# A change to a kernel

A Trainium2 kernel in raw Bass. Each change is traced through the code before it is run; then its result is given, and at the end why.

## The inputs

The reference program's inputs, by name, type and shape:

~~~text
L0_attn_a_x: float32 [32, 512, 256]
L0_attn_a_Wc_down: float32 [256, 128]
L0_attn_a_Wq_up: float32 [128, 256]
L0_attn_a_Wkv_up: float32 [128, 32]
L0_attn_a_Wc_proj: float32 [256, 256]
L0_attn_b_Wq: float32 [256, 256]
L0_attn_b_Wk: float32 [256, 256]
L0_attn_b_Wv: float32 [256, 256]
L0_attn_b_Wo: float32 [256, 256]
L0_ffn_wf: float32 [256, 256]
L0_ffn_uf: float32 [256, 256]
L0_ffn_bf: float32 [256]
L0_ffn_wi: float32 [256, 256]
L0_ffn_ui: float32 [256, 256]
L0_ffn_bi: float32 [256]
L0_ffn_wc: float32 [256, 256]
L0_ffn_uc: float32 [256, 256]
L0_ffn_bc: float32 [256]
L0_ffn_wo: float32 [256, 256]
L0_ffn_uo: float32 [256, 256]
L0_ffn_bo: float32 [256]
L0_ffn_in_c: float32 [256]
~~~

## The kernel

This version passes the check below. Parts that the changes do not touch are left out, as marked.

~~~python
from contextlib import ExitStack
from concourse import mybir
ALU = mybir.AluOpType
ACT = mybir.ActivationFunctionType
AX = mybir.AxisListType
F32 = mybir.dt.float32
F32R = mybir.dt.float32r
BF16 = mybir.dt.bfloat16
I32 = mybir.dt.int32
P = 128
NB = 32
T = 512
C = 256
KC = C // P
TB = T // P
H = 16
D = C // H
# ... lines 18 to 29 stand in the diff
W_KV = 14
NW = 15
# ... lines 32 to 45 stand in the diff
VW = D + 1
GW = 3 * VW + 32
LN_OPS = TB + 3 + 3 + 1 + 1 + TB
# ... lines 49 to 80 stand in the diff
UNIT_OF = {"q0": 0, "q1": 1, "kv": 2, "k0": 2, "k1": 3}
BIAS = ["b0", "b1"]
# ... lines 83 to 90 left out
for _ph in "AB":
    _all = [use for u in sorted(EVENTS[_ph]) for use in EVENTS[_ph][u]]
    STRETCHES += [(_ph + "pro0", 1, EARLY[_ph] + LATE[_ph]), (_ph + "pro1", 1, EARLY[_ph] + MAX0),
                  (_ph + "first", 1, [use for use in _all if use not in LAST]),
                  (_ph + "body", NB - 1, _all),
                  (_ph + "last", 1, LAST), (_ph + "bias", 1, BIAS)]
STRETCHES.append(("C", NB // XC, OUTC))
ROUNDS = {"E": (NB + 2, 0), "L": (NB + 1, 0), "A": (NB, 0), "M": (NB, UH), "V": (NB, 3)}
# ... lines 99 to 108 stand in the diff
    "c_sum": ("A", 6, 6), "c_new": ("A", 1, 1), "c_low": ("A", 1, 1),
    "max_full": ("M", UA, UA), "max_taken": ("M", UA, UA),
}
def freed(u, buffers):
    return u - buffers + 1 if u >= buffers else max(v for v in range(UA) if v % buffers == u) + 1 - UA
# ... lines 114 to 119 left out
class Pass:
    def __init__(self, name):
        self.name = name
        self.shared = name == "A"
        self.split = SPLIT[name]
        self.first = steps(name, *LAST, "move3")
        self.all = steps(name)
    def round(self, use, b):
        if use in LAST:
            return b - 1
        if use in EARLY[self.name]:
            return b + 2
        return b if use in ["y0", "y1", "y2", "move3"] + MAX1 else b + 1
    def val(self, sem, n, k):
        kind, ra, rb = RATES[sem]
# ... lines 135 to 139 left out
class Work:
    def __init__(self, key, it=0):
        self.order, self.start, self.base, self.it = ORDER[key] + (it,)
    def slot(self, use):
        return (self.start + self.order.index(use)) % 2
    def count(self, slot, k):
        return self.it * (len(self.order) // 2) + (self.base[slot] + k)
    def nth(self, use):
        return self.order.index(use) // 2
# ... lines 149 to 156 left out
def build(nc, x, wts, cols, bo_rows, out):
    ctx = ExitStack()
    with ctx:
        def sb(name, shape, dt=F32):
            return ctx.enter_context(nc.sbuf_tensor(name, shape, dt))
        def sem(name):
# ... lines 163 to 169 stand in the diff
        wh = sb("wh", [P, W_COLS], F32R)
        wl = sb("wl", [P, W_COLS], F32R)
        x_in = sb("x_in", [P, TB, C])
        x_res = sb("x_res", [P, TB, C])
        xn = sb("xn", [P, TB, C])
        xT_h = sb("xT_h", [P, KC, T], F32R)
# ... lines 176 to 185 stand in the diff
        y_raw = sb("y_raw", [P, 2, T])
        tok = sb("tok", [P, TB, C])
        tT_h = sb("tT_h", [P, KC, T], F32R)
        tT_l = sb("tT_l", [P, KC, T], F32R)
        x_new = sb("x_new", [P, TB, C])
        gate = sb("gate", [P, 3, KC, T])
        cell = sb("cell", [P, KC, T])
        c_h = sb("c_h", [P, KC, T], F32R)
        c_l = sb("c_l", [P, KC, T], F32R)
# ... lines 195 to 201 stand in the diff
        power = sb("power", [P, TB])
        ident = sb("ident", [P, P])
        ident_b = sb("ident_b", [P, P], BF16)
        neg_mask = sb("neg_mask", [P, P], BF16)
        tick = sb("tick", [1, 1 + P_BUFS])
        col = sb("col", [P, 8])
        bo_sb = sb("bo_sb", [P, C])
        ps_exp = ctx.enter_context(nc.psum_tensor("ps_exp", [P, EXP_BANKS, 512], F32))
        ps_max = ctx.enter_context(nc.psum_tensor("ps_max", [P, MAX_BANKS, 512], F32))
        ps_y = ctx.enter_context(nc.psum_tensor("ps_y", [P, 512], F32))
        ps_w = ctx.enter_context(nc.psum_tensor("ps_w", [P, 2, 512], F32))
        S = {name: sem(name) for name in RATES}
        work_full = [sem(f"work_full{i}") for i in range(2)]
        work_free = [sem(f"work_free{i}") for i in range(2)]
        zeroed, consts, ident_cast = sem("zeroed"), sem("consts"), sem("ident_cast")
        w_raw = [sem(f"w_raw{i}") for i in range(6)]
        w_high, w_low = sem("w_high"), sem("w_low")
        small_loaded, col_half = sem("small_loaded"), sem("col_half")
        c_start = sem("c_start")
        c_loaded = [sem(f"c_loaded{i}") for i in range(XC)]
        ln_c = sem("ln_c")
        high_c, tanh_c, sum_c = sem("high_c"), sem("tanh_c"), sem("sum_c")
        out_stored = [sem(f"out_stored{i}") for i in range(XC)]
# ... lines 225 to 231 stand in the diff
        block = ctx.enter_context(nc.Block())
        def wait(eng, ph, name, n, k):
            value = ph.val(name, n, k)
            if isinstance(value, int) and value <= 0:
                return
            eng.wait_ge(S[name], value)
        def wait_full(eng, w, use):
            eng.wait_ge(work_full[w.slot(use)], w.count(w.slot(use), w.nth(use) + 1))
        def wait_read(eng, w, *uses, bank_of=None):
            need = {}
            for use in uses:
                if bank_of and w.order.index(use) > w.order.index(bank_of):
                    need = {slot: max(need.get(slot, 0), 0) for slot in range(2)}
                    continue
                need[w.slot(use)] = max(need.get(w.slot(use), 0), w.nth(use) + 1)
            if bank_of:
                need[w.slot(bank_of)] = max(need.get(w.slot(bank_of), 0), w.nth(bank_of))
            for slot, k in need.items():
                value = w.count(slot, k)
# ... lines 251 to 259 stand in the diff
        def _(sp):
            sp.dma_start(col[:, :], cols).then_inc(small_loaded, 16)
            sp.dma_start(bo_sb[:, :], bo_rows).then_inc(small_loaded, 16)
            for i in range(NW):
                if i >= 6:
                    sp.wait_ge(w_low, i - 5)
                sp.dma_start(gate[:, (i % 6) // 2, i % 2, :], wts[i]).then_inc(w_raw[i % 6], 16)
            def load(ph, b):
                sp.dma_start(x_in[:, :, :], (x_v if ph.shared else x1_v)[b]).then_inc(S["x_loaded"], 16)
            def load_residual(ph, b):
                if not ph.shared:
                    wait(sp, ph, "x2_stored", b, 16)
                sp.dma_start(x_res[:, :, :], (x_v if ph.shared else x1_v)[b]).then_inc(S["xres_loaded"], 16)
# ... lines 273 to 302 stand in the diff
            def attention(ph, b, w, first=False, last=False):
                wait(sp, ph, "ln_x", b + 1, LN_OPS)
                if not ph.shared:
# ... lines 306 to 308 left out
                wait(sp, ph, "scores_full", b, 0)
                stack_half(ph, b, 1)
# ... lines 311 to 318 stand in the diff
                if not ph.shared and not last:
                    store_x2(ph, b + 2)
                max_rows(ph, b + 1, 0, w, MAX0)
            for ph in (pass_a, pass_b):
# ... lines 323 to 325 left out
                for n in range(2):
                    load(ph, n)
                    if not ph.shared:
# ... lines 329 to 336 stand in the diff
                            wait(sp, ph, "ln_x2", 0, LN_OPS)
                            wait(sp, ph, "x2_stored", 0, 16)
                max_rows(ph, 0, 0, Work(ph.name + "pro1"), MAX0)
                attention(ph, 0, Work(ph.name + "first"), first=True)
# ... lines 341 to 345 left out
            wait(sp, pass_b, "x_stored", NB - 1, 16)
            wait(sp, pass_b, "ln_x2", NB + 1, LN_OPS)
            wait(sp, pass_b, "ln_a", NB - 1, LN_OPS)
            wait(sp, pass_b, "y_copied", NB - 1, 4)
            wait_read(sp, Work("Bbias"), *BIAS)
            for i in range(XC):
                sp.dma_start(x_c[i], x3_v[i]).then_inc(c_loaded[i], 16)
            def store_c(t, last=False):
                for i in range(XC):
                    sp.wait_ge(sum_c, 2 * XC * t + (2 * i + 2))
                    sp.dma_start(out_v[XC * t + i], x_c[i]).then_inc(out_stored[i], 16)
                    if not last:
                        sp.wait_ge(out_stored[i], 16 * t + 16)
                        sp.dma_start(x_c[i], x3_v[XC * t + (XC + i)]).then_inc(c_loaded[i], 16)
            with sp.Fori(0, NB // XC - 1) as t:
                store_c(t)
            store_c(NB // XC - 1, last=True)
# ... lines 363 to 371 stand in the diff
            pool.memset(ident[:, :], 0.0).then_inc(zeroed, 1)
            pool.memset(neg_mask[:, :], 0.0).then_inc(zeroed, 1)
            pool.memset(tick[:, :], 0.0)
# ... lines 375 to 395 stand in the diff
                wait(pool, ph, "exp_done", t, u + 1)
                at = 1 + u % P_BUFS
                pool.tensor_tensor(tick[:, at:at + 1], tick[:, 0:1], tick[:, 0:1], ALU.mult)
                pr = probs[:, u % P_BUFS, 0:n * width].rearrange("p (h n) -> p h n", h=n)[:, :, 0:P]
# ... lines 400 to 407 left out
            def attention(ph, b, table):
                for u in range(UA):
                    mask(ph, b, u)
# ... lines 411 to 425 stand in the diff
                with pool.Fori(0, NB - 1) as t:
                    attention(ph, t + 1, ph.all)
                rstd_of(ph, NB - 1, "post")
# ... lines 429 to 442 left out
        def _(act):
            act.wait_ge(small_loaded, 32)
            act.activation(col[:, 0:4], col[:, 0:4], ACT.Copy, scale=0.5).then_inc(col_half, 1)
            act.activation(col[:, 6:8], col[:, 6:8], ACT.Copy, scale=2.0).then_inc(col_half, 1)
            act.wait_ge(col_half, 2)
            def copy_high(ph, w, use, dst, name):
                wait_full(act, w, use)
                act.activation(dst, ps_w[:, w.slot(use), :], ACT.Copy).then_inc(S[name], 1)
            def first_part(ph, n, w, use):
                unit = UNIT_OF[use]
                wait(act, ph, f"written{unit % 2}", n, 0)
                wait_full(act, w, use)
                if use == "kv":
# ... lines 456 to 465 stand in the diff
                    wait(act, ph, "v_moved", n, 0)
                wait_full(act, w, use)
                bank = ps_w[:, w.slot(use), :]
                if ph.shared:
                    src, dst = bank[:, 0:2 * P].rearrange("p (b n) -> p b n", b=2)[:, :, D:2 * D], \
                        v_next[:, 2 * i:2 * i + 2, 0, :]
                else:
                    src, dst = bank, v_next[:, 2 * i:2 * i + 2, :, :].rearrange("p b h d -> p (b h d)")
                ins = act.activation(dst, src, ACT.Copy)
# ... lines 475 to 481 stand in the diff
            def exps(ph, t, u):
                heads, _, width = EXP_UNITS[u % NU]
                used = len(heads) * width
                wait(act, ph, "pv_done", t, quads_freed(u, P_BUFS))
                wait(act, ph, "scores_full", t, u + 1)
                act.activation(probs[:, u % P_BUFS, 0:used], ps_exp[:, u % EXP_BANKS, 0:used], ACT.Exp)\
                    .then_inc(S["exp_done"], 1)
            def copy_y(ph, t, g):
                wait(act, ph, "pv_done", t, NQ * (g + 1))
                act.activation(y_raw[:, g % 2, :], ps_y[:, :], ACT.Copy).then_inc(S["y_copied"], 1)
            def gates(ph, n, w, use):
                m, g = divmod(int(use[1]), 3)
                wait_full(act, w, use)
                act.activation(gate[:, g, m, :], ps_w[:, w.slot(use), :], ACT.Tanh,
                               bias=col[:, 2 * g + m:2 * g + m + 1], scale=0.5 if g < 2 else 1.0)\
                    .then_inc(work_free[w.slot(use)], 1)
            def step(ph, b, w, use):
# ... lines 499 to 505 left out
                elif use == "lat":
                    copy_high(ph, w, use, lat_h[:, :], "high_l")
                elif use[1] == "T":
                    copy_high(ph, w, use, tT_h[:, int(use[-1]), :], "high_a")
                elif use[0] == "h":
# ... lines 511 to 518 stand in the diff
                    values(ph, n, w, use)
                elif use[0] == "m":
                    max_high(ph, n, w, use)
                elif use[0] == "g":
# ... lines 523 to 560 left out
        def _(dve):
            for i in range(NW):
                dve.wait_ge(w_raw[i % 6], 16 * (i // 6 + 1))
                raw = gate[:, (i % 6) // 2, i % 2, :]
                cut = slice(512 * i, min(512 * i + 512, W_COLS))
                raw = raw[:, 0:cut.stop - cut.start]
# ... lines 567 to 573 stand in the diff
            def first_state(n):
                done = 4 * n
                dve.memset(cell[:, :, :], 0.0).then_inc(c_start, 1)
# ... lines 577 to 586 left out
            def token_sums(src, s, first=0, end=TB):
                for b in range(first, end):
                    dve.bn_stats(stats[:, b, :], src[:, b, :]).then_inc(s, 1)
# ... lines 590 to 603 left out
            def norm_apply(src, dst, s, count):
                mean, y = ln_t[:, 3, :], ln_t[:, 2, :]
                dve.wait_ge(s, count(TB + 8))
                for b in range(TB):
                    dve.tensor_scalar(dst[:, b, :], src[:, b, :], mean[:, b:b + 1], y[:, b:b + 1],
                                      ALU.subtract, ALU.mult).then_inc(s, 1)
            def low(ph, w, use, dst, high, name, n, k):
                wait(dve, ph, name, n, k)
                dve.tensor_tensor(dst, ps_w[:, w.slot(use), :], high.bitcast(F32), ALU.subtract)\
                    .then_inc(work_free[w.slot(use)], 1)
            def take_max(ph, n, half, u):
                heads, qb, width = MAX_UNITS[u % NU]
                h0 = 8 * half + 4 * (u // NU) + heads[0]
                k = len(heads)
                wait(dve, ph, "max_full", n, half * UH + u + 1)
                dve.tensor_reduce(neg_max[:, qb, h0:h0 + k],
                                  ps_max[:, u % MAX_BANKS, 0:k * width].rearrange("p (h n) -> p h n", h=k),
                                  AX.X, ALU.max, negate=True).then_inc(S["max_taken"], 1)
            def max_low(ph, n, w, use):
# ... lines 623 to 629 stand in the diff
                norm_sums(S["ln_x"], lambda k: ph.val("ln_x", n, k))
            def add_bias(ph, n, w, use, first):
                i = int(use[1])
                if i == 0 and not first:
                    wait(dve, ph, "x_stored", n - 2, 0)
                wait_full(dve, w, use)
                dve.tensor_tensor(x_new[:, 2 * i:2 * i + 2, :].rearrange("p b c -> p (b c)"),
                                  ps_w[:, w.slot(use), :],
                                  c_bias[:, 2 * i:2 * i + 2, :].rearrange("p b c -> p (b c)"), ALU.add)\
                    .then_inc(work_free[w.slot(use)], 1)
            def ln_x2(ph, n):
# ... lines 641 to 646 left out
                token_sums(x_in, S["ln_x2"])
                norm_sums(S["ln_x2"], lambda k: ph.val("ln_x2", n, k))
# ... lines 649 to 657 stand in the diff
                if g == 0:
                    wait_read(dve, w, "v0", "v1")
                wait(dve, ph, "pv_done", n, NQ * (g + 1) - NQ * GROUPS)
                heads = 1 if ph.shared else 4
                src = v_next[:, :, 0:1, :] if ph.shared else v_next[:, :, 4 * g:4 * g + heads, :]
                dve.tensor_copy(v_heads[g][:, :, 0:heads, 0:D], src).then_inc(S["v_moved"], 1)
            def normalise(ph, t, w, g):
                use = f"y{g}"
                wait_full(dve, w, use)
                bank = ps_w[:, w.slot(use), :].rearrange("p (b j d) -> p b j d", b=TB, j=4)
                dve.reciprocal(inv[:, g % 2, :, :], bank[:, :, :, D]).then_inc(S["inv_sum"], 1)
                wait(dve, ph, "inv_sum", t, g + 1)
                dve.tensor_tensor(tok[:, :, 64 * g:64 * g + 64].rearrange("p b (j d) -> p b j d", d=D),
                                  bank[:, :, :, 0:D], inv[:, g % 2, :, :].unsqueeze(3).to_broadcast([P, TB, 4, D]),
                                  ALU.mult).then_inc(work_free[w.slot(use)], 1)
            def post(ph, n, w):
# ... lines 674 to 746 left out
            for ph in (pass_a, pass_b):
# ... lines 748 to 766 left out
                for i in range(2):
                    use = BIAS[i]
                    wait_full(dve, w, use)
                    for b in range(2):
                        ins = dve.tensor_tensor(c_bias[:, 2 * i + b, :], ps_w[:, w.slot(use), b * C:(b + 1) * C],
# ... lines 772 to 782 left out
            def out_c(t, w, last=False):
                for i in range(XC):
                    for k in range(KC):
                        use = f"cT{i}{k}"
                        dve.wait_ge(high_c, 2 * XC * t + (2 * i + k + 1))
                        dve.tensor_tensor(turned_c[i % 2][1][:, k, :], ps_w[:, w.slot(use), :],
                                          turned_c[i % 2][0][:, k, :].bitcast(F32), ALU.subtract)\
                            .then_inc(work_free[w.slot(use)], 1)
                    if not (last and i == XC - 1):
                        norm_ahead(t, i + 1)
                    for half in range(2):
                        use = f"ch{i}{half}"
                        wait_full(dve, w, use)
                        dve.tensor_tensor(h_c[i][:, 2 * half:2 * half + 2, :],
                                          ps_w[:, w.slot(use), :].rearrange("p (b c) -> p b c", c=C),
                                          c_bias[:, 2 * half:2 * half + 2, :], ALU.add)\
                            .then_inc(work_free[w.slot(use)], 1)
            norm_ahead(0, 0)
            with dve.Fori(0, NB // XC - 1) as t:
                out_c(t, Work("C", t))
# ... lines 803 to 809 stand in the diff
                n = 3 * len(terms)
                i = 0
                for lh, ll, rh, rl in terms:
                    for a, b in ((lh, rh), (lh, rl), (ll, rh)):
                        ins = pe.matmul(dst, a, b, start=first and i == 0, stop=last and i == n - 1)
# ... lines 815 to 819 left out
            def filled(ins, w, use):
                ins.then_inc(work_full[w.slot(use)], 1)
            def turn(w, use, src, k, *made):
                bank = claim(w, use, *made)
                for b in range(TB):
                    ins = pe.transpose(bank[:, b * P:(b + 1) * P], src[:, b, k * P:(k + 1) * P], ident[:, :])
                filled(ins, w, use)
            def by_token(w, use, i, hi, lo, tile, *made):
                bank = claim(w, use, *made)
                for b in range(2):
                    blk = slice((2 * i + b) * P, (2 * i + b + 1) * P)
                    ins = exact(bank[:, b * C:(b + 1) * C],
# ... lines 832 to 838 left out
            def parts_of_x(ph, n, w, use):
                if ph.shared:
# ... lines 841 to 843 left out
                    if use == "lat":
                        bank = claim(w, use, *made)
                        ins = exact(bank, [(wh[:, cut + k * P:cut + (k + 1) * P], wl[:, cut + k * P:cut + (k + 1) * P],
                                            xT_h[:, k, :], xT_l[:, k, :]) for k in range(KC)])
                    else:
                        bank = claim(w, use, *made)
                        ins = exact(bank, [(wh[:, cut:cut + P], wl[:, cut:cut + P],
                                            lat_h[:, :], lat_l[:, :])])
                else:
                    bank = claim(w, use, "x2T0", "x2T1")
                    ins = by_width(w, use, int(use[1]), W_BQ if use[0] == "q" else W_BK, xT_h, xT_l, bank)
                filled(ins, w, use)
            def values(ph, n, w, use):
                i = int(use[1])
                if ph.shared:
                    wait(pe, ph, "kv_copied", n, 1)
                    bank = claim(w, use)
                    for b in range(2):
                        blk = slice((2 * i + b) * P, (2 * i + b + 1) * P)
                        ins = pe.transpose(bank[:, b * P:(b + 1) * P], kv_sb[:, blk], ident[:, :])
                    filled(ins, w, use)
# ... lines 865 to 881 stand in the diff
                bank = claim(w, use)
                for b in range(2):
                    ins = pe.transpose(bank[0:8, b * P:(b + 1) * P],
# ... lines 885 to 902 stand in the diff
                g, q = u // NU, QUAD_END[u % NU]
# ... lines 904 to 907 left out
                for unit in QUADS[q]:
                    heads, kb, width = EXP_UNITS[unit]
                    at = (g * NU + unit) % P_BUFS
                    for i, j in enumerate(heads):
                        v = 0 if ph.shared else VW * j
                        ins = pe.matmul(ps_y[32 * j:32 * j + 32, T - width:T], v_sb[:, kb, g, v:v + 32],
                                        probs[:, at, i * width:(i + 1) * width],
                                        start=(kb == 0), stop=(kb == TB - 1))
                ins.then_inc(S["pv_done"], 1)
            def turn_y(ph, t, w, g):
                use = f"y{g}"
                wait(pe, ph, "y_copied", t, g + 1)
                bank = claim(w, use)
                for b in range(TB):
                    ins = pe.transpose(bank[:, b * P:(b + 1) * P], y_raw[:, g % 2, b * P:(b + 1) * P], ident[:, :])
# ... lines 923 to 1009 left out
    def get(name):
        return np.asarray(inputs["L0_" + name])
# ... lines 1012 to 1018 left out
    for at, name in ((W_F, "ffn_wf"), (U_F, "ffn_uf"), (W_I, "ffn_wi"), (U_I, "ffn_ui"), (W_G, "ffn_wc"),
                     (U_G, "ffn_uc"), (W_O, "ffn_wo"), (U_O, "ffn_uo"), (W_BQ, "attn_b_Wq"), (W_BK, "attn_b_Wk"),
                     (W_BV, "attn_b_Wv"), (W_BO, "attn_b_Wo")):
# ... lines 1022 to 1037 left out
~~~

## The check

Each version is built for the chip and then run in the instruction-level simulator with its race detector on. The run must end, and the outputs must be finite and agree with the reference within bounds. A version can fail by a data race, a semaphore race, a deadlock, NaN or inf, wrong values, a read of memory that it has not written, or a refusal by the build. The simulator fills memory that was never written with NaN and refuses most reads of bytes that still belong to an earlier tile. The race detector takes semaphore waits and drains, with what follows from them, as order. Queue order serves between TensorE's matmuls and transposes, except in the row-tile case below; on another engine it does not order a compute instruction's write after an earlier compute instruction's read, whatever the distance. It also counts as data races, when nothing orders them, two engines on one PSUM bank and 32-partition quadrant, reads included; two matmuls from different row tiles of one tiling mode into one bank and quadrant; and two Pool instructions in which different Q7 cores both read or both write the same 16 partitions, the cores being counted from each operand's start partition. A wait on an engine's compute instruction covers its earlier compute instructions. Most reads of SBUF or PSUM bytes last written under another tensor's name are refused, padding included.

## Change 1, to the kernel above

~~~diff
--- before.py
+++ after.py
@@ -18,12 +18,12 @@
 SCALE = 0.25
 EPS = 1e-5
 NEG = -1e30
-Q_PARTS = (0, 1, 2, 0, 1, 0)
-K_PARTS = (2, 1, 0, 1, 0, 0)
-Q_RUNS = ((0, 0, 3), (3, 0, 2), (5, 0, 1))
-K_RUNS = ((0, 0, 3), (3, 1, 2), (5, 2, 1))
-ROWS = D * len(Q_PARTS)
+Q_RUNS = ((0, 0, 1), (1, 0, 2))
+K_RUNS = ((0, 0, 2), (2, 0, 1))
+ROWS = D * 3
 STACK = ROWS + 2
+SIDE = P // 2
+SIDES = (0, 1)
 W_DOWN_Q, W_PROJ = 0, 1
 W_F, U_F, W_I, U_I, W_G, U_G, W_O, U_O = range(2, 10)
 W_BQ, W_BK, W_BV, W_BO = range(10, 14)
@@ -32,14 +32,14 @@
 W_COLS = (NW - 1) * 512 + P
 GATES = ((W_F, U_F), (W_I, U_I), (W_G, U_G))
 EXP_UNITS = [((j,), 0, 512) for j in range(4)] + [((j,), 1, 384) for j in range(4)] + \
-            [((0, 1), 2, 256), ((2, 3), 2, 256), ((0, 1, 2, 3), 3, 128)]
+            [((0, 2), 2, 256), ((1, 3), 2, 256), ((0, 2), 3, 128), ((1, 3), 3, 128)]
 MAX_UNITS = [((j,), 3, 512) for j in range(4)] + [((j,), 2, 384) for j in range(4)] + \
-            [((0, 1), 1, 256), ((2, 3), 1, 256), ((0, 1, 2, 3), 0, 128)]
+            [((0, 2), 1, 256), ((1, 3), 1, 256), ((0, 2), 0, 128), ((1, 3), 0, 128)]
 NU = len(EXP_UNITS)
 UA = 4 * NU
 UH = 2 * NU
 EXP_BANKS, MAX_BANKS, P_BUFS, PV_LAG = 3, 2, 8, 3
-QUADS = [(0, 1, 2, 3), (4, 5, 6, 7), (8, 9), (10,)]
+QUADS = [(0, 1, 2, 3), (4, 5, 6, 7), (8, 9), (10, 11)]
 NQ = len(QUADS)
 GROUPS = 4
 QUAD_END = {units[-1]: q for q, units in enumerate(QUADS)}
@@ -49,32 +49,31 @@
 LN_COUNT = {"lnx": "ln_x", "ln2": "ln_x2", "post": "ln_a"}
 MAX0, MAX1 = ["m00", "m01"], ["m10", "m11"]
 EVENTS = {
-    "A": {0: ["lat"], 2: ["q0"], 4: ["q0+", "y3", "move3"], 5: ["kv"], 6: ["kv+", "yT0", "yT1"],
-          8: ["o0", "o1", "post"], 9: ["v0"], 10: ["v1"], 11: ["q1"], 12: ["q1+", "post+"], 13: ["sT0", "sT1"],
-          16: ["g0-", "g0", "y0"], 18: ["move0"], 19: MAX1, 20: ["g1-", "g1", "lnx"], 23: ["g2-"],
-          24: ["g2", "lnx+", "y1"], 26: ["move1"], 29: ["g3-", "g3", "c0"], 31: ["g4-", "g4"],
-          35: ["g5-", "g5"], 36: ["y2", "move2"], 38: MAX0, 39: ["xT0", "xT1"], 41: ["c1", "state"]},
-    "B": {0: ["x2T0", "x2T1"], 2: ["q0"], 4: ["q0+", "y3", "move3", "k0"], 6: ["k0+", "yT0"], 7: ["yT1", "q1"],
-          8: ["q1+", "o0", "o1", "post"], 9: ["v0"], 10: ["v1"], 13: ["post+", "k1"],
-          14: ["k1+", "sT0", "sT1"], 16: ["g0-"], 17: ["y0", "move0", "g0"], 19: MAX1, 20: ["g1-"],
-          21: ["g1", "lnx"], 23: ["g2-"], 24: ["g2", "lnx+"], 25: ["xT0", "xT1"], 26: ["y1", "move1"],
-          27: ["h0", "h1"], 28: ["c0"], 29: ["g3-", "ln2"], 30: ["g3"], 31: ["g4-", "g4", "ln2+"],
-          37: ["y2", "move2"], 38: MAX0, 39: ["g5-", "g5"], 41: ["c1"], 42: ["state"]},
+    "A": {0: ["lat"], 2: ["q0"], 4: ["y3", "move3"], 5: ["kv"], 7: ["yT0", "yT1"], 9: ["o0", "o1", "post"],
+          10: ["v0"], 11: ["v1"], 12: ["q1"], 13: ["post+"], 14: ["sT0", "sT1"], 17: ["g0-", "g0", "y0"],
+          20: ["move0"], 21: [*MAX1], 22: ["g1-", "g1", "lnx"], 25: ["g2-"], 26: ["g2", "lnx+", "y1"], 28: ["move1"],
+          32: ["g3-", "g3", "c0"], 34: ["g4-", "g4"], 38: ["g5-", "g5"], 39: ["y2", "move2"], 41: [*MAX0],
+          43: ["xT0", "xT1"], 45: ["c1", "state"]},
+    "B": {0: ["x2T0", "x2T1"], 2: ["q0"], 4: ["y3", "move3", "k0"], 7: ["yT0"], 8: ["yT1", "q1"],
+          9: ["o0", "o1", "post"], 10: ["v0"], 11: ["v1"], 14: ["post+", "k1"], 15: ["sT0", "sT1"], 17: ["g0-"],
+          19: ["y0", "move0", "g0"], 21: [*MAX1], 22: ["g1-"], 23: ["g1", "lnx"], 25: ["g2-"], 26: ["g2", "lnx+"],
+          27: ["xT0", "xT1"], 28: ["y1", "move1"], 29: ["h0", "h1"], 31: ["c0"], 32: ["g3-", "ln2"], 33: ["g3"],
+          34: ["g4-", "g4", "ln2+"], 40: ["y2", "move2"], 41: [*MAX0], 43: ["g5-", "g5"], 45: ["c1"], 46: ["state"]},
 }
 MAX_SLOTS = {
-    "A": {5: 2, 6: 3, 7: 1, 8: 2, 10: 1, 11: 1, 13: 2, 14: 3, 15: 1, 16: 2, 17: 2, 18: 2, 25: 1, 26: 1,
-          27: 2, 28: 3, 29: 2, 30: 2, 31: 2, 32: 2, 33: 2, 34: 2, 35: 2, 36: 1},
-    "B": {4: 2, 6: 2, 7: 2, 8: 2, 10: 1, 11: 1, 12: 1, 13: 1, 14: 2, 16: 1, 17: 3, 18: 4, 25: 1, 26: 2,
-          27: 2, 28: 2, 29: 2, 30: 1, 33: 1, 34: 3, 35: 3, 36: 4, 37: 1},
+    "A": {5: 1, 6: 1, 7: 1, 9: 1, 11: 1, 13: 1, 15: 1, 16: 1, 17: 1, 18: 1, 19: 1, 20: 1,
+          27: 1, 28: 1, 29: 1, 30: 1, 31: 1, 32: 1, 33: 1, 34: 1, 35: 1, 36: 1, 37: 1, 38: 1},
+    "B": {4: 1, 6: 1, 7: 1, 8: 1, 10: 1, 12: 1, 14: 1, 16: 1, 17: 1, 18: 1, 19: 1, 20: 1,
+          27: 1, 28: 1, 29: 1, 30: 1, 31: 1, 32: 1, 36: 1, 37: 1, 38: 1, 39: 2, 40: 1},
 }
 def max_units(name, slot):
-    first = sum(k for s, k in MAX_SLOTS[name].items() if s < slot)
-    return [(1, i) if i < UH else (0, i - UH) for i in range(first, first + MAX_SLOTS[name].get(slot, 0))]
+    first = sum(2 * k for s, k in MAX_SLOTS[name].items() if s < slot)
+    return [(1, i) if i < UH else (0, i - UH) for i in range(first, first + 2 * MAX_SLOTS[name].get(slot, 0))]
 LAST = ["y3", "yT0", "yT1", "o0", "o1", "post", "post+", "sT0", "sT1", "g0-", "g0", "g1-", "g1", "g2-", "g2",
         "c0", "g3-", "g3", "g4-", "g4", "g5-", "g5", "c1", "state"]
 EARLY = {"A": ["lnx", "lnx+", "xT0", "xT1"], "B": ["lnx", "lnx+", "xT0", "xT1", "h0", "h1", "ln2", "ln2+"]}
-LATE = {"A": ["lat", "q0", "q0+", "kv", "kv+", "v0", "v1", "q1", "q1+"],
-        "B": ["x2T0", "x2T1", "q0", "q0+", "k0", "k0+", "q1", "q1+", "v0", "v1", "k1", "k1+"]}
+LATE = {"A": ["lat", "q0", "kv", "v0", "v1", "q1"],
+        "B": ["x2T0", "x2T1", "q0", "k0", "q1", "v0", "v1", "k1"]}
 MOVES = ["move0", "move1", "move2", "move3"]
 NOT_ON_ACT = MOVES + ["c0", "c1", "state"] + [use + more for use in LN_COUNT for more in ("", "+")]
 SPLIT = {"A": ["q0", "kv", "q1"], "B": ["q0", "k0", "q1", "k1"]}
@@ -99,10 +98,10 @@
 RATES = {
     "x_loaded": ("E", 16, 16), "ln_x": ("E", LN_OPS, LN_OPS), "ln_x2": ("E", 0, LN_OPS),
     "high_e": ("E", 2, 2), "h_tanh": ("E", 0, 2), "x2_sum": ("E", 0, 2), "x2_stored": ("A", 0, 16),
-    "high_l": ("L", 1, 2), "part1": ("L", 3, 4), "part2": ("L", 3, 4), "part3": ("L", 3, 4),
+    "high_l": ("L", 1, 2), "part1": ("L", 3, 4),
     "kv_copied": ("L", 1, 0),
-    "written0": ("L", 96, 96), "written1": ("L", 48, 96), "stacked0": ("L", 96, 96), "stacked1": ("A", 96, 96),
-    "m_high0": ("L", 2, 2), "m_high1": ("A", 2, 2), "m_loaded0": ("L", 32, 32), "m_loaded1": ("A", 32, 32),
+    "written0": ("L", 64, 64), "written1": ("L", 32, 64), "stacked0": ("L", 128, 128), "stacked1": ("A", 128, 128),
+    "m_high0": ("L", 2, 2), "m_high1": ("A", 2, 2), "m_loaded0": ("L", 64, 64), "m_loaded1": ("A", 64, 64),
     "scores_full": ("A", UA, UA), "exp_done": ("A", UA, UA), "masked": ("A", UA, UA), "pv_done": ("A", GROUPS * NQ, GROUPS * NQ),
     "y_copied": ("A", 4, 4), "inv_sum": ("A", 4, 4), "high_a": ("A", 4, 4), "v_moved": ("V", 4, 4),
     "xres_loaded": ("A", 16, 16), "x_stored": ("A", 16, 16), "ln_a": ("A", LN_OPS, LN_OPS),
@@ -163,7 +162,7 @@
             return ctx.enter_context(nc.semaphore(name))
         x1_dram = nc.dram_tensor("x1_dram", (NB, T, C), F32, kind="Internal").ap()
         x3_dram = nc.dram_tensor("x3_dram", (NB, T, C), F32, kind="Internal").ap()
-        scratch = nc.dram_tensor("scratch", (2, 2, 3, D, 8, T), BF16, kind="Internal").ap()
+        scratch = nc.dram_tensor("scratch", (2, 2, 2, D, 8, T), F32R, kind="Internal").ap()
         def tokens(a):
             return a.rearrange("b (t p) c -> b p t c", p=P)
         x_v, x1_v, x3_v, out_v = tokens(x), tokens(x1_dram), tokens(x3_dram), tokens(out)
@@ -176,10 +175,9 @@
         xT_l = sb("xT_l", [P, KC, T], F32R)
         lat_h = sb("lat_h", [P, T], F32R)
         lat_l = sb("lat_l", [P, T], F32R)
-        parts = sb("parts", [P, 4, 3, T], BF16)
-        rest = sb("rest", [P, 2, T])
-        qs = sb("qs", [P, H, T], BF16)
-        ks = sb("ks", [P, H, T], BF16)
+        parts = sb("parts", [P, 4, 2, T], F32R)
+        qs = sb("qs", [P, H // 2, T], F32R)
+        ks = sb("ks", [P, H // 2, T], F32R)
         v_next = sb("v_next", [P, TB, H, D])
         v_sb = sb("v_sb", [P, TB, GROUPS, GW])
         probs = sb("probs", [P, P_BUFS, 512])
@@ -195,7 +193,8 @@
         c_bias = sb("c_bias", [P, TB, C])
         kv_sb = c_bias[:, 0:2, :].rearrange("p b c -> p (b c)")
         neg_max = sb("neg_max", [P, TB, H])
-        m_part = [sb(f"m_part{i}", [8, 2, T // 2], BF16) for i in range(2)]
+        m_both = sb("m_both", [40, 2, T // 2], F32R)
+        m_part = [m_both[0:8, :, :], m_both[32:40, :, :]]
         inv = sb("inv", [P, 2, TB, 4])
         stats = sb("stats", [P, TB, 6])
         ln_t = sb("ln_t", [P, 6, TB])
@@ -225,7 +224,7 @@
         v_heads = [v_sb[:, :, g, 0:4 * VW].rearrange("p b (h d) -> p b h d", d=VW) for g in range(GROUPS)]
         def by_tokens(a):
             return a.rearrange("p k (a c) -> p (k a) c", c=C)
-        x_c = (x_in[:, :, :], x_res[:, :, :], by_tokens(y_raw[:, :, :]), by_tokens(rest[:, :, :]))
+        x_c = (x_in[:, :, :], x_res[:, :, :], by_tokens(y_raw[:, :, :]), by_tokens(parts[:, 0, :, :].bitcast(F32)))
         h_c = (x_new[:, :, :],) + tuple(by_tokens(gate[:, g, :, :]) for g in range(3))
         norm_c = (xn, tok)
         turned_c = ((xT_h, xT_l), (tT_h, tT_l))
@@ -251,9 +250,11 @@
                 if not (isinstance(value, int) and value == 0):
                     eng.wait_ge(work_free[slot], value)
         def part(unit, i):
-            return parts[:, unit, i if unit < 2 else 2 - i, :]
-        def k_head(ph, head):
-            return head - head % 8 if ph.shared else head
+            return parts[:, unit, i, :]
+        def rows_of(head, n):
+            return slice(SIDE * (head % 2), SIDE * (head % 2) + n)
+        def k_pair(ph, head):
+            return 4 * (head // 8) if ph.shared else head // 2
         pass_a, pass_b = Pass("A"), Pass("B")
         nc.disable_value_cache = True
         @block.sync
@@ -273,30 +274,34 @@
             def store_x2(ph, n):
                 wait(sp, ph, "x2_sum", n, 2)
                 sp.dma_start(x1_v[n], x_in[:, :, :]).then_inc(S["x2_stored"], 16)
-            def write_half(ph, n, half):
+            def write_half(ph, n, half, w):
                 wait(sp, ph, f"stacked{half}", n, 0)
                 if ph.shared and half == 0:
                     wait(sp, ph, "stacked1", n, 0)
                 for k in range(1 if ph.shared and half else 2):
-                    unit = half + 2 * k
-                    wait(sp, ph, "part3", n, 2 * half + k + 1)
+                    wait_read(sp, w, f"q{half}" if k == 0 else "kv" if ph.shared else f"k{half}")
                     heads = 1 if ph.shared and k else 8
-                    for i in range(3):
+                    for i in range(2):
                         sp.dma_start(scratch[half, k, i, :, 0:heads, :].rearrange("d g n -> g d n"),
-                                     parts[0:D * heads, unit, i, :]).then_inc(S[f"written{half}"], 16)
+                                     parts[0:D * heads, half + 2 * k, i, :]).then_inc(S[f"written{half}"], 16)
             def stack_half(ph, n, half):
-                wait(sp, ph, f"written{half}", n, 48 if ph.shared and half else 96)
+                wait(sp, ph, f"written{half}", n, 32 if ph.shared and half else 64)
                 for k, (dst, runs) in enumerate(((qs, Q_RUNS), (ks, K_RUNS))):
-                    heads = 1 if ph.shared and k else 8
-                    for at, first, blocks in runs:
-                        sp.dma_start(dst[D * at:D * (at + blocks), 8 * half:8 * half + heads, :],
-                                     scratch[0 if ph.shared and k else half, k, first:first + blocks, :, 0:heads, :]
-                                     .rearrange("j d g n -> (j d) g n")).then_inc(S[f"stacked{half}"], 16)
+                    one = ph.shared and k
+                    for side in SIDES:
+                        heads = slice(0, 1) if one else slice(side, 8, 2)
+                        pairs = slice(4 * half, 4 * half + (1 if one else 4))
+                        for at, first, blocks in runs:
+                            sp.dma_start(dst[SIDE * side + D * at:SIDE * side + D * (at + blocks), pairs, :],
+                                         scratch[0 if one else half, k, first:first + blocks, :, heads, :]
+                                         .rearrange("j d g n -> (j d) g n")).then_inc(S[f"stacked{half}"], 16)
             def max_rows(ph, n, half, w, uses):
                 wait_read(sp, w, *uses)
                 for i in range(2):
-                    sp.dma_start(qs[ROWS + i:ROWS + i + 1, 8 * half:8 * half + 8, :],
-                                 m_part[i][:, :, :]).then_inc(S[f"m_loaded{half}"], 16)
+                    for side in SIDES:
+                        at = SIDE * side + ROWS + i
+                        sp.dma_start(qs[at:at + 1, 4 * half:4 * half + 4, :],
+                                     m_part[i][side:8:2, :, :]).then_inc(S[f"m_loaded{half}"], 16)
             def store(ph, b, w):
                 wait_read(sp, w, "o0", "o1")
                 sp.dma_start((x1_v if ph.shared else x3_v)[b], x_new[:, :, :]).then_inc(S["x_stored"], 16)
@@ -311,8 +316,8 @@
                 if not first:
                     store(ph, b - 1, w)
                     load_residual(ph, b)
-                write_half(ph, b + 1, 0)
-                write_half(ph, b + 1, 1)
+                write_half(ph, b + 1, 0, w)
+                write_half(ph, b + 1, 1, w)
                 max_rows(ph, b, 1, w, MAX1)
                 wait(sp, ph, "scores_full", b, UH)
                 stack_half(ph, b + 1, 0)
@@ -329,8 +334,8 @@
                         store_x2(ph, n)
                     if n == 0:
                         load_residual(ph, 0)
-                        write_half(ph, 0, 0)
-                        write_half(ph, 0, 1)
+                        write_half(ph, 0, 0, Work(ph.name + "pro0"))
+                        write_half(ph, 0, 1, Work(ph.name + "pro0"))
                         stack_half(ph, 0, 0)
                         wait(sp, ph, "ln_x", 0, LN_OPS)
                         if not ph.shared:
@@ -363,9 +368,9 @@
             for i in range(XC):
                 sp.wait_ge(out_stored[i], 16 * (NB // XC))
             for i in range(2):
-                wait(sp, pass_b, f"written{i}", NB, 96)
-            wait(sp, pass_b, "stacked0", NB, 96)
-            wait(sp, pass_b, "m_loaded0", NB, 32)
+                wait(sp, pass_b, f"written{i}", NB, 64)
+            wait(sp, pass_b, "stacked0", NB, 128)
+            wait(sp, pass_b, "m_loaded0", NB, 64)
         nc.disable_value_cache = False
         @block.gpsimd
         def _(pool):
@@ -375,21 +380,16 @@
             pool.memset(power[:, :], -0.5)
             pool.memset(v_sb[:, :, :, :], 0.0).then_inc(zeroed, 1)
             pool.wait_ge(zeroed, 3)
-            pool.memset(ks[ROWS:P, :, :], 1.0).then_inc(consts, 1)
-            pool.wait_ge(consts, 1)
+            for side in SIDES:
+                pool.memset(ks[SIDE * side + 32:SIDE * side + SIDE, :, :].bitcast(F32), 1.0).then_inc(consts, 1)
+            pool.wait_ge(consts, 2)
             for g in range(GROUPS):
                 pool.memset(v_heads[g][:, :, :, D:D + 1], 1.0).then_inc(consts, 1)
             pool.affine_select(out=ident[:, :], in_=ident[:, :], compare_op=ALU.not_equal, fill=1.0,
                                base=0, pattern=[[-1, P]], channel_multiplier=1).then_inc(consts, 1)
             pool.affine_select(out=neg_mask[:, :], in_=neg_mask[:, :], compare_op=ALU.is_ge, fill=NEG,
                                base=0, pattern=[[-1, P]], channel_multiplier=1).then_inc(consts, 1)
-            pool.wait_ge(consts, 3 + GROUPS)
-            def third_part(ph, n, use):
-                unit, at = UNIT_OF[use], ph.split.index(use)
-                wait(pool, ph, "part2", n, at + 1)
-                wait(pool, ph, f"written{unit % 2}", n, 0)
-                pool.tensor_tensor(part(unit, 2), rest[:, at % 2, :], part(unit, 1),
-                                   ALU.subtract).then_inc(S["part3"], 1)
+            pool.wait_ge(consts, 4 + GROUPS)
             def mask(ph, t, u):
                 heads, _, width = EXP_UNITS[u % NU]
                 n = len(heads)
@@ -411,15 +411,10 @@
                     for use in table.get(u + 1, []):
                         if use[:-1] in LN_COUNT:
                             rstd_of(ph, ph.round(use, b), use[:-1])
-                    for use in table.get(u - 1, []):
-                        if use[:-1] in ph.split:
-                            third_part(ph, b + 1, use[:-1])
             for ph in (pass_a, pass_b):
                 norms = [use for use in EARLY[ph.name] if use in LN_COUNT]
                 for use in norms:
                     rstd_of(ph, 0, use)
-                for use in ph.split:
-                    third_part(ph, 0, use)
                 for use in norms:
                     rstd_of(ph, 1, use)
                 attention(ph, 0, ph.first)
@@ -456,10 +451,6 @@
                     act.activation(kv_sb, ps_w[:, w.slot(use), :], ACT.Copy).then_inc(S["kv_copied"], 1)
                 act.activation(part(unit, 0), ps_w[:, w.slot(use), :], ACT.Copy,
                                scale=SCALE if unit < 2 else 1.0).then_inc(S["part1"], 1)
-            def second_part(ph, w, use):
-                wait_read(act, w, use)
-                act.activation(part(UNIT_OF[use], 1), rest[:, ph.split.index(use) % 2, :],
-                               ACT.Copy).then_inc(S["part2"], 1)
             def values(ph, n, w, use):
                 i = int(use[1])
                 if i == 0:
@@ -475,7 +466,7 @@
                 ins.then_inc(work_free[w.slot(use)], 1)
             def max_high(ph, n, w, use):
                 half, i = int(use[1]), int(use[2])
-                wait(act, ph, f"m_loaded{1 - half}", n, 32 if half else 0)
+                wait(act, ph, f"m_loaded{1 - half}", n, 64 if half else 0)
                 wait_full(act, w, use)
                 act.activation(m_part[0][:, i, :], ps_w[0:8, w.slot(use), 0:T // 2], ACT.Copy)\
                     .then_inc(S[f"m_high{half}"], 1)
@@ -511,8 +502,6 @@
                     wait_read(act, w, use)
                     h = x_new[:, 2 * int(use[1]):2 * int(use[1]) + 2, :]
                     act.activation(h, h, ACT.Tanh).then_inc(S["h_tanh"], 1)
-                elif use[-1] == "+":
-                    second_part(ph, w, use[:-1])
                 elif use in UNIT_OF:
                     first_part(ph, n, w, use)
                 elif use[0] == "v":
@@ -567,7 +556,7 @@
                 dve.tensor_copy(wh[:, cut], raw).then_inc(w_high, 1)
                 dve.wait_ge(w_high, i + 1)
                 dve.tensor_tensor(wl[:, cut], raw, wh[:, cut].bitcast(F32), ALU.subtract).then_inc(w_low, 1)
-            dve.wait_ge(consts, 3 + GROUPS)
+            dve.wait_ge(consts, 4 + GROUPS)
             dve.tensor_copy(ident_b[:, :], ident[:, :]).then_inc(ident_cast, 1)
             dve.wait_ge(small_loaded, 32)
             dve.wait_ge(col_half, 2)
@@ -623,7 +612,7 @@
                 half, i = int(use[1]), int(use[2])
                 wait(dve, ph, f"m_high{half}", n, i + 1)
                 dve.tensor_tensor(m_part[1][:, i, :], ps_w[0:8, w.slot(use), 0:T // 2],
-                                  m_part[0][:, i, :], ALU.subtract).then_inc(work_free[w.slot(use)], 1)
+                                  m_part[0][:, i, :].bitcast(F32), ALU.subtract).then_inc(work_free[w.slot(use)], 1)
             def ln_x(ph, n):
                 wait(dve, ph, "x_loaded", n, 16)
                 token_sums(x_in, S["ln_x"])
@@ -649,9 +638,8 @@
             def split(ph, n, w, use):
                 unit, at = UNIT_OF[use], ph.split.index(use)
                 wait(dve, ph, "part1", n, at + 1)
-                wait(dve, ph, "part3", n, at - 1)
-                dve.scalar_tensor_tensor(out=rest[:, at % 2, :], in0=ps_w[:, w.slot(use), :],
-                                         scalar=SCALE if unit < 2 else 1.0, in1=part(unit, 0),
+                dve.scalar_tensor_tensor(out=part(unit, 1), in0=ps_w[:, w.slot(use), :],
+                                         scalar=SCALE if unit < 2 else 1.0, in1=part(unit, 0).bitcast(F32),
                                          op0=ALU.mult, op1=ALU.subtract)\
                     .then_inc(work_free[w.slot(use)], 1)
             def move_values(ph, n, w, g):
@@ -803,7 +791,7 @@
             out_c(NB // XC - 1, Work("C", NB // XC - 1), last=True)
         @block.tensor
         def _(pe):
-            pe.wait_ge(consts, 3 + GROUPS)
+            pe.wait_ge(consts, 4 + GROUPS)
             pe.wait_ge(ident_cast, 1)
             pe.wait_ge(w_low, NW)
             def exact(dst, terms, first=True, last=True):
@@ -865,17 +853,26 @@
                 else:
                     by_token(w, use, i, xT_h, xT_l, W_BV)
             def scores_max(ph, n, half, u):
+                if u % 2:
+                    return
                 heads, qb, width = MAX_UNITS[u % NU]
                 if u == 0:
-                    wait(pe, ph, f"stacked{half}", n, 96)
-                wait(pe, ph, "max_taken", n, half * UH + u - MAX_BANKS + 1)
-                for i, j in enumerate(heads):
-                    head = 8 * half + 4 * (u // NU) + j
-                    bank = ps_max[:, u % MAX_BANKS, i * width:(i + 1) * width]
-                    pe.matmul(bank, qs[0:ROWS, head, qb * P:(qb + 1) * P],
-                              ks[0:ROWS, k_head(ph, head), 0:width], start=True, stop=False)
-                    ins = pe.matmul(bank[:, width - P:width], ident_b[:, :], neg_mask[:, :], start=False, stop=True)
-                ins.then_inc(S["max_full"], 1)
+                    wait(pe, ph, f"stacked{half}", n, 128)
+                wait(pe, ph, "max_taken", n, half * UH + u + 2 - MAX_BANKS)
+                for i in range(len(heads)):
+                    for v in (u, u + 1):
+                        head = 8 * half + 4 * (u // NU) + MAX_UNITS[v % NU][0][i]
+                        rows = rows_of(head, ROWS)
+                        pe.matmul(ps_max[:, v % MAX_BANKS, i * width:(i + 1) * width],
+                                  qs[rows, head // 2, qb * P:(qb + 1) * P], ks[rows, k_pair(ph, head), 0:width],
+                                  start=True, stop=False)
+                    for turn_of in SIDES:
+                        for v in (u, u + 1):
+                            rows = rows_of(v + turn_of, SIDE)
+                            ins = pe.matmul(ps_max[:, v % MAX_BANKS, (i + 1) * width - P:(i + 1) * width],
+                                            ident_b[rows, :], neg_mask[rows, :], start=False, stop=turn_of == 1)
+                            if turn_of == 1 and i == len(heads) - 1:
+                                ins.then_inc(S["max_full"], 1)
             def max_turn(ph, n, w, use):
                 half, i = int(use[1]), int(use[2])
                 wait(pe, ph, "max_taken", n, half * UH + UH)
@@ -885,18 +882,23 @@
                                        neg_max[:, 2 * i + b, 8 * half:8 * half + 8], ident[:, :])
                 filled(ins, w, use)
             def scores_exp(ph, t, u):
+                if u % 2:
+                    return
                 heads, kb, width = EXP_UNITS[u % NU]
                 if u == 0:
-                    wait(pe, ph, "m_loaded0", t, 32)
+                    wait(pe, ph, "m_loaded0", t, 64)
                 if u == UH:
-                    wait(pe, ph, "m_loaded1", t, 32)
-                wait(pe, ph, "exp_done", t, freed(u, EXP_BANKS))
-                for i, j in enumerate(heads):
-                    head = 4 * (u // NU) + j
-                    ins = pe.matmul(ps_exp[:, u % EXP_BANKS, i * width:(i + 1) * width],
-                                    ks[0:STACK, k_head(ph, head), kb * P:(kb + 1) * P],
-                                    qs[0:STACK, head, T - width:T], start=True, stop=True)
-                ins.then_inc(S["scores_full"], 1)
+                    wait(pe, ph, "m_loaded1", t, 64)
+                wait(pe, ph, "exp_done", t, freed(u + 1, EXP_BANKS))
+                for i in range(len(heads)):
+                    for v in (u, u + 1):
+                        head = 4 * (u // NU) + EXP_UNITS[v % NU][0][i]
+                        rows = rows_of(head, STACK)
+                        ins = pe.matmul(ps_exp[:, v % EXP_BANKS, i * width:(i + 1) * width],
+                                        ks[rows, k_pair(ph, head), kb * P:(kb + 1) * P],
+                                        qs[rows, head // 2, T - width:T], start=True, stop=True)
+                        if i == len(heads) - 1:
+                            ins.then_inc(S["scores_full"], 1)
             def product(ph, t, u):
                 if u % NU not in QUAD_END:
                     return
~~~

### Trace

**Step 1. The diff in order.**
- Constants: three part products instead of six, so ROWS = 48 and STACK = 50. SIDE = 64.
- EXP_UNITS and MAX_UNITS: 12 units. QUADS ends in (10, 11). EVENTS, MAX_SLOTS and LATE are rewritten, and the `+` steps of q and k go.
- RATES: `part2` and `part3` go. `written` is 64 (32 for half 1 in A), `stacked` 128, `m_loaded` 64.
- `scratch`, `parts`, `qs` and `ks` become F32R, with two heads per column slot at partitions 0 and 64. `rest` goes and `m_both` is new.
- SP: `write_half`, `stack_half`, `max_rows`, end waits.
- Pool: two ks memsets, `consts` target 4+GROUPS, `third_part` gone.
- ACT: `second_part` gone. DVE: `split` writes `part(unit, 1)`.
- PE: `scores_max` and `scores_exp` run units in pairs from rows 0.. and 64...

**Step 2. Unit arithmetic.** NU = 12, UA = 48, UH = 24. MAX_SLOTS A has 24 entries of 1, so 48 units. B has 12 before slot 27, then 6+3+2+1 = 12, so 48 too. Every even unit starts a pair, and a pair shares qb and width. Head parity equals unit parity: units 8 and 9 hold (0,2) and (1,3). These counts hold.

**Step 3. DMA counts.** `write_half`: 2 k × 2 parts × 16 = 64, and 32 for the shared half 1. `stack_half`: 2 operands × 2 sides × 2 runs × 16 = 128. `max_rows`: 2 × 2 × 16 = 64. All match RATES and the waits. Q rows are parts 0,0,1 and K rows 0,1,0, giving q0k0, q0k1, q1k0, a sensible three-term product. For the shared K, both sides of pair 0 (or 4) get head 0, which `k_pair` reads.

**Step 4. Does dropping `part3` uncover `parts`?** `write_half` now waits on `work_free` of the q or k use. DVE posts it on the `scalar_tensor_tensor` that writes part 1, after waiting for `part1`, posted by ACT on part 0. Both parts are covered. For reuse, ACT waits for `written{unit%2}` before part 0, and DVE follows ACT through `part1`. The removed waits belonged to `rest`, which no longer exists.

**Step 5. Space and aliases.** Before: parts 12288 + rest 4096 + qs and ks 32768 + m_part 2048 = 51200 bytes per partition. After: 16384 + 32768 + 2048 = 51200. No growth. `x_c[3]` now aliases `parts[:, 0]`, whose last reader is the `written0` DMA. `stack_half(ph, b + 1, 0)` makes SP wait for those DMAs before the phase-C loads. 2×512 fp32 is 4 KiB, the right size.

**Step 6. Pool constants.** `consts` gets 2 + 4 + 1 + 1 = 8 = 4+GROUPS. The memsets start at partitions 32 and 96, 32 partitions each. Rows 48 and 49 (112 and 113) of ks keep 1.0, and rows 32..47 are replaced by the stacking DMAs. Those come behind PE work that waits for consts 8. Rows 50..63 are not read by STACK = 50. The writes go through a `bitcast(F32)` view of an F32R tensor. Whether the builder objects is not something the Trainium skill says; 1.0 itself is exact.

**Step 7. `max_low` operands.** The output starts at partition 32 with in0 in PSUM at 0 and in1 in SBUF at 0. There is only one SBUF tensor input, so no two SBUF inputs start in different quadrants. `m_part[i][side:8:2]` has 4×2×256 = 2048 elements, as does the destination 4×512. This is sound.

**Step 8. `scores_exp` banks.** Pair (0,1) uses banks 0 and 1; pair (2,3) uses banks 2 and 0. Unit 3 is on side 1 (rows 64..113) in bank 0, where unit 0 wrote from side 0. Are those two row tiles ordered? `wait(pe, ph, "exp_done", t, freed(u + 1, EXP_BANKS))` with u = 2 gives freed(3,3) = 1, so the exp of unit 0 is done, and that waited for `scores_full`. At u = 0, freed(1,3) = 46+1-48 = -1, which is count 47 of the previous round and covers unit 45 in bank 0. In the middle, u = 24 waits freed(25,3) = 23, covering units 21 and 22. At u = 46, freed(47,3) = 45 covers units 43 and 44. Inside a unit all matmuls come from one side. This function is ordered.

**Step 9. `scores_max`, first pair by hand.** u = 0, heads (0) and (1), qb = 3, width 512, i = 0. MAX_BANKS = 2. In issue order:
1. scores v = 0: rows 0:48, bank 0, start.
2. scores v = 1: rows 64:112, bank 1, start.
3. turn_of 0, v = 0: `rows_of(0, SIDE)` = 0:64, bank 0, columns 384:512.
4. turn_of 0, v = 1: rows 64:128, bank 1.
5. turn_of 1, v = 0: `rows_of(1, SIDE)` = 64:128, bank 0, columns 384:512.
6. turn_of 1, v = 1: `rows_of(2, SIDE)` = 0:64, bank 1.

Matmuls 3 and 5 both have 64 contraction rows and 128 output partitions, so the tiling mode is the same. Their row tiles are 0 and 64. They write the same columns of bank 0 in all four quadrants. Matmuls 4 and 6 are the mirror in bank 1.

**Step 10. Is there an order between 3 and 5?** Between them stands only matmul 4. The only waits are `wait(pe, ph, "max_taken", n, half * UH + u + 2 - MAX_BANKS)` and, at u = 0, the one on `stacked{half}`, both before the whole pair. No semaphore is posted until `max_full` on matmuls 5 and 6, and PE waits for nothing in between. Queue order does not serve across row tiles of one tiling mode in one bank and quadrant. The Trainium skill's PSUM page says that different row tiles may not access one bank at the same time and that software must synchronise them; two such writes raise a collision, or give silently wrong sums at small widths. The alternation of banks keeps adjacent matmuls apart, but it is no ordering: 5 can start on row tile 64 as soon as 4 leaves it, while 3 may still be in bank 0.

**Step 11. Later trips.** u = 8, heads (0,2), width 256: the i = 1 scores matmul on side 0 also follows the i = 0 turn_of 1 mask from side 1 in bank 0, with no wait. u = 22 is the same with width 128. Across pairs, u = 2 waits for max_taken 2, which closes that boundary. So the conflict is inside every pair, from the prologue of pass A onward, on any schedule.

**Step 12. Other effects.** Each half of the identity adds its own 64 rows of the mask, so the sum would be the full mask; the values are right in order. `max_full` is posted twice per pair, for u then u+1, matching `max_taken`. `scores_max` and `scores_exp` show no semaphore shortfall in their printed waits.

**Step 13. Weighing.** The one fault that follows from printed lines is the pair of mask matmuls from row tiles 0 and 64 into one `ps_max` bank without a wait. It is certain and comes in the first maximum computation. A build objection to the F32 view of ks is only possible. The forecast is a data race on a PSUM bank.

Verdict before the run: it fails with a data race (chance of passing: 8 in 100).

### Result

The version was refused by the build.

~~~text
ValueError: only gpsimd can initiate dmas that cast (dtypes that differ, or float32r to float32r), but attempted to cast in_=AP(tensor=SBTensorHandle(name='parts', shape=VecI64([128, 4, 2, 512]), dtype=dt.float32r, base_partition=0, manual_sbuf_range=None, manual_base_name=None, donated_from=None), offset=0, ap=[[4096, 128], [1, 512]], const_val=None, runtime_checks=(), dep_tracking_offset=None) to out=AP(tensor=DRamTensorHandle(name='scratch', shape=VecI64([2, 2, 2, 16, 8, 512]), dtype=dt.float32r, base_partition=0, manual_sbuf_range=None, manual_base_name=None, donated_from=None), offset=0, ap=[[512, 8], [4096, 16], [1, 512]], const_val=None, runtime_checks=(), dep_tracking_offset=None)
  line 1037, in kernel: build(nc, *args, result)
  line 260, in build: @block.sync
  line 337, in _: write_half(ph, 0, 0, Work(ph.name + "pro0"))
  line 285, in write_half: sp.dma_start(scratch[half, k, i, :, 0:heads, :].rearrange("d g n -> g d n"),
~~~

## Trying a fix

The message names the first DMA of `write_half(ph, 0, 0, ...)`: 128 partitions of `parts`, row 4096 = 4·2·512, offset 0, into `scratch`. Both are float32r, which counts as a cast that only gpsimd may initiate. The change made `scratch`, `parts`, `qs`, `ks` and `m_both` F32R; these were BF16. `stack_half` and `max_rows` repeat the slip with F32R destinations on SP. A repair can move the bits as F32: declare `scratch` F32 and bitcast the SBUF ends, so compute keeps its F32R writes and matmuls. Behind it waits the fault of trace steps 9 to 11: half masks from row tiles 0 and 64 meet in one `ps_max` bank. One mask matmul over all 128 rows per bank removes it and keeps the paired scores.

~~~diff
--- before.py
+++ after.py
@@ -163,5 +163,5 @@
         x1_dram = nc.dram_tensor("x1_dram", (NB, T, C), F32, kind="Internal").ap()
         x3_dram = nc.dram_tensor("x3_dram", (NB, T, C), F32, kind="Internal").ap()
-        scratch = nc.dram_tensor("scratch", (2, 2, 2, D, 8, T), F32R, kind="Internal").ap()
+        scratch = nc.dram_tensor("scratch", (2, 2, 2, D, 8, T), F32, kind="Internal").ap()
         def tokens(a):
             return a.rearrange("b (t p) c -> b p t c", p=P)
@@ -284,5 +284,5 @@
                     for i in range(2):
                         sp.dma_start(scratch[half, k, i, :, 0:heads, :].rearrange("d g n -> g d n"),
-                                     parts[0:D * heads, half + 2 * k, i, :]).then_inc(S[f"written{half}"], 16)
+                                     parts[0:D * heads, half + 2 * k, i, :].bitcast(F32)).then_inc(S[f"written{half}"], 16)
             def stack_half(ph, n, half):
                 wait(sp, ph, f"written{half}", n, 32 if ph.shared and half else 64)
@@ -293,5 +293,5 @@
                         pairs = slice(4 * half, 4 * half + (1 if one else 4))
                         for at, first, blocks in runs:
-                            sp.dma_start(dst[SIDE * side + D * at:SIDE * side + D * (at + blocks), pairs, :],
+                            sp.dma_start(dst[SIDE * side + D * at:SIDE * side + D * (at + blocks), pairs, :].bitcast(F32),
                                          scratch[0 if one else half, k, first:first + blocks, :, heads, :]
                                          .rearrange("j d g n -> (j d) g n")).then_inc(S[f"stacked{half}"], 16)
@@ -301,6 +301,6 @@
                     for side in SIDES:
                         at = SIDE * side + ROWS + i
-                        sp.dma_start(qs[at:at + 1, 4 * half:4 * half + 4, :],
-                                     m_part[i][side:8:2, :, :]).then_inc(S[f"m_loaded{half}"], 16)
+                        sp.dma_start(qs[at:at + 1, 4 * half:4 * half + 4, :].bitcast(F32),
+                                     m_part[i][side:8:2, :, :].bitcast(F32)).then_inc(S[f"m_loaded{half}"], 16)
             def store(ph, b, w):
                 wait_read(sp, w, "o0", "o1")
@@ -867,11 +867,9 @@
                                   qs[rows, head // 2, qb * P:(qb + 1) * P], ks[rows, k_pair(ph, head), 0:width],
                                   start=True, stop=False)
-                    for turn_of in SIDES:
-                        for v in (u, u + 1):
-                            rows = rows_of(v + turn_of, SIDE)
-                            ins = pe.matmul(ps_max[:, v % MAX_BANKS, (i + 1) * width - P:(i + 1) * width],
-                                            ident_b[rows, :], neg_mask[rows, :], start=False, stop=turn_of == 1)
-                            if turn_of == 1 and i == len(heads) - 1:
-                                ins.then_inc(S["max_full"], 1)
+                    for v in (u, u + 1):
+                        ins = pe.matmul(ps_max[:, v % MAX_BANKS, (i + 1) * width - P:(i + 1) * width],
+                                        ident_b[:, :], neg_mask[:, :], start=False, stop=True)
+                        if i == len(heads) - 1:
+                            ins.then_inc(S["max_full"], 1)
             def max_turn(ph, n, w, use):
                 half, i = int(use[1]), int(use[2])
~~~

All three SP transfers now have F32 at both ends with the same four-byte size, so no cast remains; counts and space stay. Each `ps_max` bank gets scores from one side only, and its masks use the full array, another tiling mode. `max_full` still rises once per unit. Open risks are a build rule on F32R matmul operands whose bytes arrive as F32, the rewritten event schedule, and faults in lines left out. Chance of passing: 52 in 100.

The patched version failed with a data race.

~~~text
RaceCondition: Single-core race (core 0)
WRITE(neg_max) without proper synchronization with prior op WRITE(neg_max) which is DVE instruction #87, but this WRITE is only synchronized with DVE instructions through #86.
Prior Instruction I-3391 : DVE TensorReduce wait:S[max_full]>=9 out=[dt.float32@neg_max_set+16:[[64, 128], [1, 2]]] in=[dt.float32@ps_max_set:[[1024, 128], [256, 2], [1, 256]]] op=AluOpType.max axis=AxisListType.X negate=True  update:S[max_taken]++1
Current Instruction I-3393 : DVE TensorReduce wait:S[max_full]>=10 out=[dt.float32@neg_max_set+17:[[64, 128], [1, 2]]] in=[dt.float32@ps_max_set+512:[[1024, 128], [256, 2], [1, 256]]] op=AluOpType.max axis=AxisListType.X negate=True  update:S[max_taken]++1
~~~

### A second try, on top of the first

The run shows the refusal gone and no PSUM race reported on unit 8's bank; another fault, hidden by the first, now shows. I-3391 waits for `max_full` 9, so it is `take_max` at u = 8: qb = 1, heads (0, 2), h0 = 0. It writes `neg_max` elements 16 and 17. I-3393, u = 9 with heads (1, 3), waits for 10 and writes 17 and 18. Both write 17 without a wait, and heads 2 and 3 go to wrong columns, 19 to none. The change made paired heads two apart but left the contiguous slice `h0:h0 + k`. The repair must store each maximum in its own head's column: a step of 2 makes the writes {16, 18} and {17, 19}. A wait alone would leave wrong values.

~~~diff
--- before.py
+++ after.py
@@ -606,5 +606,5 @@
                 k = len(heads)
                 wait(dve, ph, "max_full", n, half * UH + u + 1)
-                dve.tensor_reduce(neg_max[:, qb, h0:h0 + k],
+                dve.tensor_reduce(neg_max[:, qb, h0:h0 + 2 * k - 1:2],
                                   ps_max[:, u % MAX_BANKS, 0:k * width].rearrange("p (h n) -> p h n", h=k),
                                   AX.X, ALU.max, negate=True).then_inc(S["max_taken"], 1)
~~~

One head gives the single column h0; two give h0 and h0 + 2, at most 15, inside the row of 16. All units of a half then write disjoint columns, and `max_turn` gets every head in place. Other printed users of `heads` index by j or by position. No count or space changes. The remaining risk is a later fault in the rewritten schedule, the F32R accuracy, or the aliases of the last phase. Chance of passing: 66 in 100.

The patched version passed the check.

The run confirms the two patches together (not run on a chip). The step of 2 cures the second fault with no added order. No run got past the build without the mask hunk, so no run shows that it was needed; it gives up the half-height masks alternating between row tiles. "One mask matmul over all 128 rows per bank" is true for one-head units; with two heads a bank gets two. In the first try "these were BF16" does not fit `m_both`, which is new; the two `m_part` tensors that it replaces were BF16.

## Why change 1 failed

The Trainium skill's DMA page gives the rule: a float32r source is read as float32, so a float32r destination always casts, and casts belong to the GpSimd path. Equal dtypes help only when they are not float32r; BF16 on both sides protected these copies before the change. For the second fault, adjacent heads had kept the columns of two units disjoint, so their Vector writes needed no wait between them.

On a chip. The build refuses this version, so no program exists and nothing reaches a chip.

The trace in hindsight. The counts of step 3 hold, but the step stopped at the increments of `write_half`, `stack_half` and `max_rows` and never asked whether an SP queue may move the new dtype. Step 1 had noted that `scratch`, `parts`, `qs` and `ks` become F32R. Those declarations beside `sp.dma_start`, with the DMA page's float32r sentence, decided the case. Step 6 worried about `bitcast(F32)` on a memset, the very view whose absence was fatal in the DMAs.

The race of steps 9 to 11 was not run, though the check's rule on row tiles supports it; the patched version no longer has the half masks. What is false in step 13 is "The one fault that follows from printed lines": the DMA refusal follows from printed lines too, and it comes at the build, before any race can show. The overlapping columns of `neg_max` follow from them as well. In step 4, "The removed waits belonged to `rest`" is too wide: `third_part` waited for `written` before it wrote `part(unit, 2)`, a slice of `parts`, and the `part3` wait of `write_half` covered that slice. The slice is gone too, so nothing is left uncovered.

No step visited `take_max`, although step 2 read the new heads (0,2) and (1,3). Step 12's clean bill covered the mask sum and the semaphores only.

To carry over. When a change turns buffers into float32r, check every DMA that touches them: on the SP or ACT queue a float32r destination counts as a cast even from a float32r source, so, where both ends are SBUF or `Internal` DRAM as here, make both sides float32, by declaration or by a view, or issue the DMA from GpSimd. When it also changes the heads in a unit, check every consumer that assumed they were adjacent.
